# A change to a kernel

A Trainium2 kernel in Tile. Each change is traced through the code before it is run; then its result is given, and at the end why.

## The inputs

From the reference program:

~~~python
kernel_name = 'mk_seq_preln_d1_jaxref_r4_d8db09'
~~~

The reference program's inputs, by name, type and shape:

~~~text
L0_attn_x: float32 [8, 1024, 512]
L0_attn_W_to_kv: float32 [128, 512]
L0_attn_W_compress: float32 [64, 128]
L0_attn_ln_gamma: float32 [64]
L0_attn_ln_beta: float32 [64]
L0_attn_W_q_comp: float32 [64, 64]
L0_attn_W_kv_comp: float32 [128, 64]
L0_attn_W_comp2lat: float32 [128, 64]
L0_attn_W_out_res: float32 [512, 128]
L0_attn_b_out_res: float32 [512]
L0_ffn_W1: float32 [2048, 512]
L0_ffn_W2: float32 [512, 2048]
L0_ffn_W3: float32 [2048, 512]
~~~

## The kernel

This version passes the check below. Lines that stand in the diff are not repeated here, as marked.

~~~python
from contextlib import ExitStack
import numpy as np
import concourse.bass as bass
# ... lines 4 to 10 stand in the diff
AF = mybir.ActivationFunctionType
ALU = mybir.AluOpType
# ... lines 13 to 23 stand in the diff
    tc: tile.TileContext,
    x: bass.AP,
    wkv: bass.AP,
    wcT: bass.AP,
    wqkT: bass.AP,
    wv2: bass.AP,
    gam2: bass.AP,
    bet: bass.AP,
    wc2l: bass.AP,
    woutT: bass.AP,
    bout: bass.AP,
    w1t: bass.AP,
    w3t: bass.AP,
    w2t: bass.AP,
    cosd: bass.AP,
    sind: bass.AP,
    maskd: bass.AP,
    hadd: bass.AP,
    out: bass.AP,
):
# ... lines 44 to 310 stand in the diff
        OS = sp.tile([128, 512], F16, tag="QS", name=f"OS{g}", bufs=2)
# ... lines 312 to 427 stand in the diff
        0.133352146, 0.100000001, 0.0749894157, 0.0562341288, 0.0421696492, 0.0316227786,
        0.0237137359, 0.0177827943, 0.0133352149, 0.00999999978, 0.00749894232, 0.00562341325,
        0.00421696482, 0.00316227786, 0.00237137382, 0.00177827943, 0.00133352145, 0.00100000005,
        0.000749894185, 0.000562341302, 0.000421696488, 0.000316227786, 0.000237137385,
        0.00017782794, 0.00013335215], dtype=np.float32)
    fr = (inv[:, None] * np.arange(T, dtype=np.float32)[None, :]).astype(np.float32)
    fr = np.tile(fr.astype(np.float64), (4, 1))
    cos, sin = np.cos(fr).astype(np.float32), np.sin(fr).astype(np.float32)
    mask = np.where(np.arange(128)[None, :] > np.arange(128)[:, None],
                    np.float32(-1e37), np.float32(0)).astype(np.float32)
    h = np.ones((1, 1), np.float32)
    while h.shape[0] < 128:
        h = np.block([[h, h], [h, -h]])
    return cos, sin, mask, h.astype(np.float32)
def kernel(**inputs):
    import concourse.bacc as bacc
    from concourse.bass_utils import run_bass_kernel_spmd
    i = {k.replace("L0_", ""): np.asarray(v) for k, v in inputs.items()}
    wq, wkvc = i["attn_W_q_comp"], i["attn_W_kv_comp"]
    wk, wv = wkvc[0:64], wkvc[64:128]
    perm = np.r_[32:64, 0:32]
    plain = np.concatenate([wq, wk], 0).T
    rot = np.concatenate([wq[perm], wk[perm]], 0).T
    wqkT = np.stack([plain, rot], 1)
    gam = i["attn_ln_gamma"].reshape(64, 1)
    def blocks(w):
        return w.reshape(16, 128, 4, 128).transpose(0, 3, 2, 1).reshape(2048, 512)
    cos, sin, mask, had = _consts()
    arrs = {
        "x": i["attn_x"].reshape(8192, 512),
        "wkv": i["attn_W_to_kv"],
        "wcT": i["attn_W_compress"].T,
        "wqkT": np.concatenate([wqkT, wqkT], 0),
        "wv2": np.concatenate([wv, wv], 1),
        "gam2": np.concatenate([gam, gam], 0),
        "bet": i["attn_ln_beta"].reshape(64, 1),
        "wc2l": i["attn_W_comp2lat"],
        "woutT": i["attn_W_out_res"].T,
        "bout": i["attn_b_out_res"],
        "w1t": blocks(i["ffn_W1"]),
        "w3t": blocks(i["ffn_W3"]),
        "w2t": i["ffn_W2"].T,
        "cosd": cos,
        "sind": sin,
        "maskd": mask,
        "hadd": had,
    }
    arrs = {k: np.ascontiguousarray(v) for k, v in arrs.items()}
    nc = bacc.Bacc("TRN2", target_bir_lowering=False, num_devices=1, dynamic_dma_scratch_size=256)
    args = [nc.dram_tensor(k, v.shape, F32, kind="ExternalInput").ap() for k, v in arrs.items()]
    args.append(nc.dram_tensor("out", (8192, 512), F32, kind="ExternalOutput").ap())
    with tile.TileContext(nc) as tc:
        tile_latent_attn__then__fwht_ffn(tc, *args)
    r = run_bass_kernel_spmd(nc, [arrs], core_ids=[0])
    return r.results[0]["out"].reshape(8, 1024, 512)
~~~

## The check

Each version is built for the chip and then run in the instruction-level simulator with its race detector on. The run must end, and the outputs must be finite and agree with the reference within bounds. A version can fail by a data race, a semaphore race, a deadlock, NaN or inf, wrong values, a read of memory that it has not written, or a refusal by the build. The simulator fills memory that was never written with NaN and refuses most reads of bytes that still belong to an earlier tile. Tile gives a tile its slot at its first write; tiles of one tag take their slots in the order in which the code first writes them, while other ready work may be reordered; a deadlock over slots is found when the kernel is built.

## Change 1, to the kernel above

~~~diff
--- before.py
+++ after.py
@@ -4,7 +4,6 @@
 import concourse.tile as tile
 from concourse import bass_isa, mybir
 from concourse._compat import with_exitstack
-from concourse.masks import make_identity
 F16 = mybir.dt.float16
 F32 = mybir.dt.float32
 I32 = mybir.dt.int32
@@ -13,11 +12,17 @@
 AX = mybir.AxisListType
 T = 1024
 D = 512
-NG = 16
+NB = 8
+NCH = 2
+NP = 8
 EPS = 1e-5
-CW = 16.0
+CW = 64.0
 HK = 2.0 ** -22 / (CW * CW)
 NSC = 16.0
+PRODS = {
+    "P1": (0, 0), "P2": (1, 2), "P3": (6, 12), "P4": (2, 10),
+    "P5": (3, 4), "P6": (4, 6), "P7": (5, 8),
+}
 @with_exitstack
 def tile_latent_attn__then__fwht_ffn(
     ctx: ExitStack,
@@ -44,267 +49,314 @@
     nc = tc.nc
     V, S, G, PE = nc.vector, nc.scalar, nc.gpsimd, nc.tensor
     const = ctx.enter_context(tc.tile_pool(name="const", bufs=1))
-    wp = ctx.enter_context(tc.tile_pool(name="wp", bufs=1))
     sp = ctx.enter_context(tc.tile_pool(name="sp", bufs=1))
-    mm = ctx.enter_context(tc.tile_pool(name="mm", bufs=4, space=bass.MemoryType.PSUM))
-    at = ctx.enter_context(tc.tile_pool(name="at", bufs=4, space=bass.MemoryType.PSUM))
+    ps = ctx.enter_context(tc.tile_pool(name="ps", bufs=1, space=bass.MemoryType.PSUM))
+    dr = ctx.enter_context(tc.tile_pool(name="dr", bufs=1, space=bass.MemoryType.DRAM))
+    def bank(name, which="at", shape=(128, 512), dt=F32):
+        return ps.tile(list(shape), dt, tag=which, name=name, bufs={"mm": 5, "at": 3}[which])
     def ftile(name):
-        return sp.tile([128, 512], F32, tag="f", name=name, bufs=7)
+        return sp.tile([128, 512], F32, tag="f", name=name, bufs=6)
+    def gtile(name):
+        return sp.tile([128, 512], F32, tag="ft", name=name, bufs=10)
+    def tmp(shape, name, dt=F32):
+        return sp.tile(shape, dt, tag="hid", name=name, bufs=16)
     def stile(shape, name, dt=F32):
         return sp.tile(shape, dt, tag="s", name=name, bufs=24)
-    def load(shape, src, name, dt=F32, tmp=False):
-        t = sp.tile(shape, dt, tag="f", name=name, bufs=7) if tmp else const.tile(shape, dt, name=name)
+    def hilo(name):
+        return sp.tile([128, 2, 512], F16, tag="sp", name=name, bufs=4)
+    def load(shape, src, name, keep=False):
+        t = const.tile(shape, F32, name=name) if keep else tmp(shape, name)
         nc.sync.dma_start(t, src)
         return t
     xt = {}
-    def load_x(g):
-        for i in range(4):
-            r = g * 512 + i * 128
-            xt[g, i] = sp.tile([128, D], F32, tag="xy", name=f"x{g}_{i}", bufs=9)
-            nc.sync.dma_start(xt[g, i], x[r : r + 128, :])
-    load_x(0)
-    ident = const.tile([128, 128], F16, name="ident")
-    make_identity(nc, ident)
-    wkv_sb = load([128, D], wkv, "wkv_sb", tmp=True)
-    wcT_sb = load([128, 64], wcT, "wcT_sb", tmp=True)
-    wqkT_sb = load([128, 2, 128], wqkT, "wqkT_sb", tmp=True)
-    wv2_sb = load([64, 128], wv2, "wv2_sb", tmp=True)
+    def load_x(b, half):
+        for i in range(4 * half, 4 * half + 4):
+            r = b * T + i * 128
+            xt[b, i] = sp.tile([128, D], F32, tag="xy", name=f"x{b}_{i}", bufs=16)
+            nc.sync.dma_start(xt[b, i], x[r : r + 128, :])
+    load_x(0, 0)
+    wkv_sb = load([128, D], wkv, "wkv_sb")
+    wcT_sb = load([128, 64], wcT, "wcT_sb")
+    wqkT_sb = load([128, 2, 128], wqkT, "wqkT_sb")
+    wv2_sb = load([64, 128], wv2, "wv2_sb")
     gam_sb = load([128, 1], gam2, "gam_sb")
     bet_sb = load([64, 1], bet, "bet_sb")
-    wc2l_sb = load([128, 64], wc2l, "wc2l_sb", tmp=True)
-    cos_sb = load([128, T], cosd, "cos_sb")
-    sin_sb = load([128, T], sind, "sin_sb")
-    mask_sb = load([128, 128], maskd, "mask_sb")
-    had_sb = load([128, 128], hadd, "had_sb")
+    wc2l_sb = load([128, 64], wc2l, "wc2l_sb")
+    load_x(0, 1)
+    wo = load([128, D], woutT, "wo")
+    bo = load([128, D], bout.partition_broadcast(128), "bo")
+    cos_sb = load([128, T], cosd, "cos_sb", True)
+    sin_sb = load([128, T], sind, "sin_sb", True)
+    mask_sb = load([128, 128], maskd, "mask_sb", True)
+    had_sb = load([128, 128], hadd, "had_sb", True)
     nhalf = const.tile([128, 4], F32, name="nhalf")
     V.memset(nhalf, -0.5)
+    phalf = const.tile([128, 2], F32, name="phalf")
+    V.memset(phalf, 0.5)
     ones = const.tile([128, 1], F32, name="ones")
     V.memset(ones, 1.0)
-    def pow2_scale(mx, c, name, n=1):
+    def pow2_scale(mx, c, name, n=1, root=False):
         red = stile([128, n], f"{name}_red")
         G.partition_all_reduce(red, mx, 128, bass_isa.ReduceOp.max)
-        V.tensor_scalar(red, red, 2.0 ** -30, None, ALU.max)
+        V.tensor_scalar(red, red, 2.0 ** -60 if root else 2.0 ** -30, None, ALU.max)
+        if root:
+            G.tensor_tensor(red, red, phalf[:, 0:n], ALU.pow)
         e = stile([128, n], f"{name}_e")
         V.tensor_scalar(e.bitcast(I32), red.bitcast(I32), 0x7F800000, None, ALU.bitwise_and)
         s = stile([128, n], f"{name}_s")
         V.reciprocal(s, e)
-        if c != 1.0:
-            V.tensor_scalar(s, s, c, None, ALU.mult)
+        V.tensor_scalar(s, s, c, None, ALU.mult)
         return e, s
     def absmax(dst, src):
         V.tensor_reduce(dst, src, AX.X, ALU.max, apply_absolute_value=True)
-    psA = at.tile([128, 256], F32, tag="at", name="psA")
-    for k in range(4):
-        PE.matmul(psA[:, k * 64 : k * 64 + 64], wkv_sb[:, k * 128 : k * 128 + 128], wcT_sb,
-                  start=True, stop=True)
-    mA = stile([128, 1], "mA")
-    absmax(mA, psA)
-    _, sA = pow2_scale(mA, 2.0 ** 13, "sA")
-    aH = const.tile([128, 256], F16, name="aH")
-    aL = const.tile([128, 256], F16, name="aL")
-    S.activation(aH, psA, AF.Copy, scale=sA)
-    V.scalar_tensor_tensor(aL, psA, sA, aH, ALU.mult, ALU.subtract)
-    epc = const.tile([128, 1], F32, name="epc")
-    V.tensor_tensor(epc, sA, sA, ALU.mult)
-    V.tensor_scalar(epc, epc, EPS * 65536.0, None, ALU.mult)
-    wg = ftile("wg")
-    wgv = wg[:, 0:256].rearrange("p (a b) -> p a b", a=2)
-    V.tensor_scalar(wg[:, 0:256], wqkT_sb.rearrange("p a b -> p (a b)"), gam_sb, None, ALU.mult)
-    V.tensor_scalar(wgv[:, 1, 0:32], wgv[:, 1, 0:32], -1.0, None, ALU.mult)
-    V.tensor_scalar(wgv[:, 1, 64:96], wgv[:, 1, 64:96], -1.0, None, ALU.mult)
-    wab = ftile("wab")
-    V.tensor_scalar(wab[:, 0:128], wgv[:, 0, :], 0.0, None, ALU.max)
-    V.tensor_scalar(wab[:, 128:256], wgv[:, 0, :], 0.0, None, ALU.min)
-    V.tensor_tensor(wab[:, 0:128], wab[:, 0:128], wab[:, 128:256], ALU.subtract)
-    wrn = ftile("wrn")
-    wrv = wrn[:, 0:128]
-    V.tensor_copy(wrv, wqkT_sb[:, 1, :])
-    V.tensor_scalar(wrv[:, 0:32], wrv[:, 0:32], -1.0, None, ALU.mult)
-    V.tensor_scalar(wrv[:, 64:96], wrv[:, 64:96], -1.0, None, ALU.mult)
-    psB = at.tile([128, 4], F32, tag="at", name="psB")
-    PE.matmul(psB[:, 0:1], wqkT_sb[0:64, 0, :], bet_sb, start=True, stop=True)
-    PE.matmul(psB[:, 1:2], wrv[0:64, :], bet_sb, start=True, stop=True)
-    PE.matmul(psB[:, 2:3], wab[0:64, 0:128], ones[0:64], start=True, stop=True)
-    rb = stile([128, 4], "rb")
-    V.tensor_copy(rb[:, 0:3], psB[:, 0:3])
-    rbd = stile([128, 1], "rbd")
-    absmax(rbd, rb[:, 0:1])
-    V.scalar_tensor_tensor(rbd, rb[:, 2:3], 8.0, rbd, ALU.mult, ALU.add)
-    _, sQ = pow2_scale(rbd, 2.0 ** 13, "sQ")
-    qbias = const.tile([128, 2], F32, name="qbias")
-    V.tensor_scalar(qbias, rb[:, 0:2], sQ, None, ALU.mult)
-    kap = const.tile([128, 1], F32, name="kap")
-    V.reciprocal(kap, sQ)
-    V.tensor_tensor(kap, kap, kap, ALU.mult)
-    V.tensor_scalar(kap, kap, 0.125, None, ALU.mult)
-    wqs = ftile("wqs")
-    V.tensor_scalar(wqs[:, 0:256], wg[:, 0:256], sQ, 1.0 / NSC, ALU.mult, ALU.mult)
-    qwH = const.tile([128, 2, 128], F16, name="qwH")
-    qwL = const.tile([128, 2, 128], F16, name="qwL")
-    V.tensor_copy(qwH.rearrange("p a b -> p (a b)"), wqs[:, 0:256])
-    V.tensor_tensor(qwL.rearrange("p a b -> p (a b)"), wqs[:, 0:256],
-                    qwH.rearrange("p a b -> p (a b)"), ALU.subtract)
-    wo = ftile("wo")
-    nc.sync.dma_start(wo, woutT)
-    V.tensor_tensor(wo, wo, wkv_sb, ALU.add)
-    psY = at.tile([64, 512], F32, tag="at", name="psY")
-    PE.matmul(psY, wc2l_sb, wo, start=True, stop=True)
-    ysb = ftile("ysb")
-    S.copy(ysb[0:64, :], psY)
-    psM = at.tile([128, 512], F32, tag="at", name="psM")
-    PE.matmul(psM, wv2_sb, ysb[0:64, :], start=True, stop=True)
-    m0 = ftile("m0")
-    S.copy(m0[0:64, :], psM[0:64, :])
-    mg = ftile("mg")
-    V.tensor_scalar(mg, psM, gam_sb, None, ALU.mult)
-    mM = stile([128, 1], "mM")
-    absmax(mM, mg)
-    eM, sM = pow2_scale(mM, 2.0 ** 13, "sM")
-    moH = const.tile([128, 512], F16, name="moH")
-    moL = const.tile([128, 512], F16, name="moL")
-    S.activation(moH, mg, AF.Copy, scale=sM)
-    V.scalar_tensor_tensor(moL, mg, sM, moH, ALU.mult, ALU.subtract)
-    im4 = const.tile([128, 1], F32, name="im4")
-    V.tensor_scalar(im4, eM, 2.0 ** -15, None, ALU.mult)
-    betb = ftile("betb")
-    V.tensor_copy(betb[0:64, 0:128], bet_sb.broadcast_to([64, 128]))
-    psb = at.tile([128, 512], F32, tag="at", name="psb")
-    PE.matmul(psb, betb[0:64, 0:128], m0[0:64, :], start=True, stop=True)
-    bo = ftile("bo")
-    nc.sync.dma_start(bo, bout.partition_broadcast(128))
-    brow = const.tile([128, 512], F32, name="brow")
-    V.tensor_tensor(brow, psb, bo, ALU.add)
-    def ln_split_T(src, rs, mu, dst, nm):
-        z = ftile(f"z{nm}")
-        V.tensor_scalar(z, src, mu, rs, ALU.subtract, ALU.mult)
-        zs = sp.tile([128, 2, 512], F16, tag="sp", name=f"zs{nm}", bufs=2)
-        S.copy(zs[:, 0, :], z)
-        G.tensor_tensor(zs[:, 1, :], z, zs[:, 0, :], ALU.subtract)
-        pt = at.tile([128, 2, 4, 128], F16, tag="at", name=f"pt{nm}")
-        for hl in range(2):
-            for k in range(4):
-                PE.transpose(pt[:, hl, k, :], zs[:, hl, k * 128 : k * 128 + 128], ident)
-        V.tensor_copy(dst, pt)
+    def setup():
+        o = {}
+        psA = bank("psA", shape=(128, 256))
+        for k in range(4):
+            PE.matmul(psA[:, k * 64 : k * 64 + 64], wkv_sb[:, k * 128 : k * 128 + 128], wcT_sb,
+                      start=True, stop=True)
+        mA = stile([128, 1], "mA")
+        absmax(mA, psA)
+        _, sA = pow2_scale(mA, 2.0 ** 13, "sA")
+        o["aH"] = const.tile([128, 256], F16, name="aH")
+        o["aL"] = const.tile([128, 256], F16, name="aL")
+        S.activation(o["aH"], psA, AF.Copy, scale=sA)
+        V.scalar_tensor_tensor(o["aL"], psA, sA, o["aH"], ALU.mult, ALU.subtract)
+        epc = const.tile([128, 1], F32, name="epc")
+        V.tensor_tensor(epc, sA, sA, ALU.mult)
+        V.tensor_scalar(epc, epc, EPS * 65536.0, None, ALU.mult)
+        o["epc"] = epc
+        wg = tmp([128, 256], "wg")
+        wgv = wg.rearrange("p (a b) -> p a b", a=2)
+        wrv = tmp([128, 128], "wrv")
+        V.tensor_copy(wrv, wqkT_sb[:, 1, :])
+        for c in (0, 64):
+            V.tensor_scalar(wrv[:, c : c + 32], wrv[:, c : c + 32], -1.0, None, ALU.mult)
+        V.tensor_scalar(wgv[:, 0, :], wqkT_sb[:, 0, :], gam_sb, None, ALU.mult)
+        V.tensor_scalar(wgv[:, 1, :], wrv, gam_sb, None, ALU.mult)
+        wab = tmp([128, 256], "wab")
+        V.tensor_scalar(wab[:, 0:128], wgv[:, 0, :], 0.0, None, ALU.max)
+        V.tensor_scalar(wab[:, 128:256], wgv[:, 0, :], 0.0, None, ALU.min)
+        V.tensor_tensor(wab[:, 0:128], wab[:, 0:128], wab[:, 128:256], ALU.subtract)
+        psB = bank("psB", shape=(128, 4))
+        PE.matmul(psB[:, 0:1], wqkT_sb[0:64, 0, :], bet_sb, start=True, stop=True)
+        PE.matmul(psB[:, 1:2], wrv[0:64, :], bet_sb, start=True, stop=True)
+        PE.matmul(psB[:, 2:3], wab[0:64, 0:128], ones[0:64], start=True, stop=True)
+        rb = stile([128, 4], "rb")
+        V.tensor_copy(rb[:, 0:3], psB[:, 0:3])
+        rbd = stile([128, 1], "rbd")
+        absmax(rbd, rb[:, 0:1])
+        V.scalar_tensor_tensor(rbd, rb[:, 2:3], 8.0, rbd, ALU.mult, ALU.add)
+        _, sQ = pow2_scale(rbd, 2.0 ** 13, "sQ")
+        o["qbias"] = const.tile([128, 2], F32, name="qbias")
+        V.tensor_scalar(o["qbias"], rb[:, 0:2], sQ, None, ALU.mult)
+        kap = const.tile([128, 1], F32, name="kap")
+        V.reciprocal(kap, sQ)
+        V.tensor_tensor(kap, kap, kap, ALU.mult)
+        V.tensor_scalar(kap, kap, 0.125, None, ALU.mult)
+        o["kap"] = kap
+        wqs = tmp([128, 256], "wqs")
+        V.tensor_scalar(wqs, wg, sQ, 1.0 / NSC, ALU.mult, ALU.mult)
+        o["qwH"] = const.tile([128, 2, 128], F16, name="qwH")
+        o["qwL"] = const.tile([128, 2, 128], F16, name="qwL")
+        V.tensor_copy(o["qwH"].rearrange("p a b -> p (a b)"), wqs)
+        V.tensor_tensor(o["qwL"].rearrange("p a b -> p (a b)"), wqs,
+                        o["qwH"].rearrange("p a b -> p (a b)"), ALU.subtract)
+        V.tensor_tensor(wo, wo, wkv_sb, ALU.add)
+        psY = bank("psY", shape=(64, 512))
+        PE.matmul(psY, wc2l_sb, wo, start=True, stop=True)
+        ysb = tmp([64, 512], "ysb")
+        S.copy(ysb, psY)
+        psM = bank("psM")
+        PE.matmul(psM, wv2_sb, ysb, start=True, stop=True)
+        m0 = tmp([64, 512], "m0")
+        S.copy(m0, psM[0:64, :])
+        mg = tmp([128, 512], "mg")
+        V.tensor_scalar(mg, psM, gam_sb, None, ALU.mult)
+        mM = stile([128, 1], "mM")
+        absmax(mM, mg)
+        eM, sM = pow2_scale(mM, 2.0 ** 13, "sM")
+        o["moH"] = const.tile([128, 512], F16, name="moH")
+        o["moL"] = const.tile([128, 512], F16, name="moL")
+        S.activation(o["moH"], mg, AF.Copy, scale=sM)
+        V.scalar_tensor_tensor(o["moL"], mg, sM, o["moH"], ALU.mult, ALU.subtract)
+        o["im4"] = const.tile([128, 1], F32, name="im4")
+        V.tensor_scalar(o["im4"], eM, 2.0 ** -15, None, ALU.mult)
+        betb = tmp([64, 128], "betb")
+        V.tensor_copy(betb, bet_sb.broadcast_to([64, 128]))
+        psb = bank("psb")
+        PE.matmul(psb, betb, m0, start=True, stop=True)
+        o["brow"] = const.tile([128, 512], F32, name="brow")
+        V.tensor_tensor(o["brow"], psb, bo, ALU.add)
+        return o
     def ln_stats(tiles, nm):
         st = stile([128, 4, 6], f"st{nm}")
-        mv = stile([128, 4, 2], f"mv{nm}")
+        mv = const.tile([128, 4, 2], F32, tag=f"mv{nm[0]}", name=f"mv{nm}", bufs=3)
         for i, tl in enumerate(tiles):
             V.bn_stats(st[:, i, :], tl)
             V.bn_aggr(mv[:, i, :], st[:, i, :])
         v4 = stile([128, 4], f"v4{nm}")
         V.tensor_scalar(v4, mv[:, :, 1], EPS, 2.0 ** -16, ALU.add, ALU.mult)
-        rs = stile([128, 4], f"rs{nm}")
+        rs = const.tile([128, 4], F32, tag=f"rs{nm[0]}", name=f"rs{nm}", bufs=3)
         G.tensor_tensor(rs, v4, nhalf, ALU.pow)
         return mv, rs
-    KH, KL, N2, zT = {}, {}, {}, {}
-    def attention(g):
-        half = g % 2
-        if g + 1 < NG:
-            load_x(g + 1)
-        xs = [xt[g, i] for i in range(4)]
+    KH, KL, N2, LN2 = {}, {}, {}, {}
+    def attention(b, half, which="at"):
+        g = f"{b}_{half}"
+        xs = [xt[b, 4 * half + i] for i in range(4)]
         mv, rs = ln_stats(xs, f"a{g}")
-        pc = at.tile([128, 4, 64], F32, tag="at", name=f"pc{g}")
-        for i in range(4):
-            z1 = sp.tile([128, 2, 4, 128], F16, tag="tp", name=f"z1{g}_{i}", bufs=3)
-            ln_split_T(xs[i], rs[:, i : i + 1], mv[:, i, 0:1], z1, f"a{g}_{i}")
-            G.tensor_tensor(xs[i], xs[i], brow, ALU.add)
+        yield
+        pc = None
+        z1s = {}
+        def tpt(name):
+            if which == "mm":
+                return tmp([128, 2, 4, 128], name, F16)
+            return sp.tile([128, 2, 4, 128], F16, tag="tp", name=name, bufs=3)
+        def cproj(i):
             n = 0
             for k in range(4):
-                for zz, ww in ((0, aH), (1, aH), (0, aL)):
-                    PE.matmul(pc[:, i, :], z1[:, zz, k, :], ww[:, k * 64 : k * 64 + 64],
+                for zz, ww in ((0, c["aH"]), (1, c["aH"]), (0, c["aL"])):
+                    PE.matmul(pc[:, i, :], z1s[i][:, zz, k, :], ww[:, k * 64 : k * 64 + 64],
                               start=(n == 0), stop=(n == 11))
                     n += 1
+        for i in range(6):
+            if i == 2:
+                pc = bank(f"pc{g}", which, (128, 4, 64))
+            if i >= 2:
+                cproj(i - 2)
+            if i < 4:
+                z = ftile(f"z{g}_{i}")
+                V.tensor_scalar(z, xs[i], mv[:, i, 0:1], rs[:, i : i + 1], ALU.subtract, ALU.mult)
+                zs = hilo(f"zs{g}_{i}")
+                S.copy(zs[:, 0, :], z)
+                G.tensor_tensor(zs[:, 1, :], z, zs[:, 0, :], ALU.subtract)
+                G.tensor_tensor(xs[i], xs[i], c["brow"], ALU.add)
+                z1s[i] = tpt(f"z1{g}_{i}")
+                nc.sync.dma_start_transpose(z1s[i].rearrange("p a b c -> p (a b) c"),
+                                            zs.rearrange("p a b -> p (a b)"))
+            yield
         st = stile([128, 4, 6], f"stc{g}")
         mc = stile([128, 4, 2], f"mvc{g}")
         for i in range(4):
             V.bn_stats(st[:, i, :], pc[:, i, :])
             V.bn_aggr(mc[:, i, :], st[:, i, :])
         vc = stile([128, 4], f"vc{g}")
-        V.tensor_scalar(vc, mc[:, :, 1], epc, NSC ** -2, ALU.add, ALU.mult)
+        V.tensor_scalar(vc, mc[:, :, 1], c["epc"], NSC ** -2, ALU.add, ALU.mult)
         rc = stile([128, 4], f"rc{g}")
         G.tensor_tensor(rc, vc, nhalf, ALU.pow)
-        nT = sp.tile([128, 512], F16, tag="nT", name=f"nT{g}", bufs=1)
-        pn = at.tile([128, 512], F16, tag="at", name=f"pn{g}")
+        yield
+        nT = sp.tile([128, 4, 128], F16, tag="nT", name=f"nT{g}", bufs=1)
+        n2 = sp.tile([128, 4, 128], F16, tag="n2", name=f"n2{g}", bufs=3)
         for i in range(4):
             nf = sp.tile([128, 64], F32, tag="nf", name=f"nf{g}_{i}", bufs=3)
             V.tensor_scalar(nf, pc[:, i, :], mc[:, i, 0:1], rc[:, i : i + 1], ALU.subtract, ALU.mult)
-            n2 = sp.tile([128, 128], F16, tag="n2", name=f"n2{g}_{i}", bufs=12)
-            V.tensor_copy(n2[:, 0:64], nf)
-            V.tensor_tensor(n2[:, 64:128], nf, n2[:, 0:64], ALU.subtract)
-            N2[half * 4 + i] = n2
-            PE.transpose(pn[:, i * 128 : i * 128 + 128], n2, ident)
-        S.copy(nT, pn)
+            V.tensor_copy(n2[:, i, 0:64], nf)
+            V.tensor_tensor(n2[:, i, 64:128], nf, n2[:, i, 0:64], ALU.subtract)
+        N2[half] = n2
+        nc.sync.dma_start_transpose(nT, n2.rearrange("p a b -> p (a b)"))
+        yield
+        yield
+        pqs = []
+        for r in range(2):
+            pq = bank(f"pq{g}_{r}", which)
+            rhs = nT.rearrange("p a b -> p (a b)")
+            PE.matmul(pq, c["qwH"][:, r, :], rhs, start=True, stop=False)
+            PE.matmul(pq, c["qwL"][:, r, :], rhs, start=False, stop=True)
+            pqs.append(pq)
         qk = []
         for r, tab in ((0, cos_sb), (1, sin_sb)):
-            pq = at.tile([128, 512], F32, tag="at", name=f"pq{g}_{r}")
-            PE.matmul(pq, qwH[:, r, :], nT, start=True, stop=False)
-            PE.matmul(pq, qwL[:, r, :], nT, start=False, stop=True)
             q = ftile(f"q{g}_{r}")
-            V.scalar_tensor_tensor(q, pq, qbias[:, r : r + 1], tab[:, half * 512 : half * 512 + 512],
-                                   ALU.add, ALU.mult)
+            V.scalar_tensor_tensor(q, pqs[r], c["qbias"][:, r : r + 1],
+                                   tab[:, half * 512 : half * 512 + 512], ALU.add, ALU.mult)
             qk.append(q)
+        yield
         G.tensor_tensor(qk[0], qk[0], qk[1], ALU.add)
         q = qk[0]
         QS = sp.tile([128, 512], F16, tag="QS", name=f"QS{g}", bufs=2)
-        kh = sp.tile([128, 512], F16, tag="K", name=f"kh{g}", bufs=6)
-        kl = sp.tile([128, 512], F16, tag="K", name=f"kl{g}", bufs=6)
+        kh = sp.tile([128, 512], F16, tag="K", name=f"kh{g}", bufs=5)
+        kl = sp.tile([128, 512], F16, tag="K", name=f"kl{g}", bufs=5)
         KH[half], KL[half] = kh, kl
+        S.copy(kh[64:128, :], q[64:128, :])
         S.copy(QS[0:64, :], q[0:64, :])
-        S.copy(kh[64:128, :], q[64:128, :])
+        V.tensor_tensor(kl[64:128, :], q[64:128, :], kh[64:128, :], ALU.subtract)
         V.tensor_tensor(QS[64:128, :], q[0:64, :], QS[0:64, :], ALU.subtract)
-        V.tensor_tensor(kl[64:128, :], q[64:128, :], kh[64:128, :], ALU.subtract)
         V.tensor_copy(kh[0:64, :], kh[64:128, :])
         V.tensor_copy(kl[0:64, :], kl[64:128, :])
-        po = at.tile([128, 512], F32, tag="at", name=f"po{g}")
+        yield
         ssum = stile([128, 4, 2], f"ss{g}")
-        for i in range(4):
+        po = None
+        live = {}
+        def scores(i):
             qi = QS[:, i * 128 : i * 128 + 128]
             chunks = [(0, 4), (1, i + 1)] if half else [(0, i + 1)]
             nm = stile([128, 2], f"nm{g}_{i}")
             pss = []
             for ci, (kk, nb) in enumerate(chunks):
                 w = nb * 128
-                ps = at.tile([128, 512], F32, tag="at", name=f"ps{g}_{i}_{ci}")
-                PE.matmul(ps[:, 0:w], qi, KH[kk][:, 0:w], start=True, stop=False)
-                PE.matmul(ps[:, 0:w], qi, KL[kk][:, 0:w], start=False, stop=True)
+                p = bank(f"ps{g}_{i}_{ci}", which)
+                PE.matmul(p[:, 0:w], qi, KH[kk][:, 0:w], start=True, stop=False)
+                PE.matmul(p[:, 0:w], qi, KL[kk][:, 0:w], start=False, stop=True)
                 if ci == len(chunks) - 1:
-                    V.tensor_tensor(ps[:, w - 128 : w], ps[:, w - 128 : w], mask_sb, ALU.add)
-                V.tensor_reduce(nm[:, ci : ci + 1], ps[:, 0:w], AX.X, ALU.max, negate=True)
-                pss.append(ps)
+                    V.tensor_tensor(p[:, w - 128 : w], p[:, w - 128 : w], mask_sb, ALU.add)
+                V.tensor_reduce(nm[:, ci : ci + 1], p[:, 0:w], AX.X, ALU.max, negate=True)
+                pss.append(p)
             bm = stile([128, 1], f"bm{g}_{i}")
             if len(chunks) == 2:
-                V.scalar_tensor_tensor(bm, nm[:, 0:1], nm[:, 1:2], kap, ALU.min, ALU.mult)
+                V.scalar_tensor_tensor(bm, nm[:, 0:1], nm[:, 1:2], c["kap"], ALU.min, ALU.mult)
             else:
-                V.tensor_tensor(bm, nm[:, 0:1], kap, ALU.mult)
-            nblk = sum(c[1] for c in chunks)
-            j = 0
+                V.tensor_tensor(bm, nm[:, 0:1], c["kap"], ALU.mult)
+            pf = []
             for ci, (kk, nb) in enumerate(chunks):
                 w = nb * 128
                 p = ftile(f"p{g}_{i}_{ci}")
-                S.activation(p[:, 0:w], pss[ci][:, 0:w], AF.Exp, bias=bm, scale=kap,
+                S.activation(p[:, 0:w], pss[ci][:, 0:w], AF.Exp, bias=bm, scale=c["kap"],
                              accum_out=ssum[:, i, ci : ci + 1])
-                ph = sp.tile([128, 2, 512], F16, tag="sp", name=f"ph{g}_{i}_{ci}", bufs=2)
+                pf.append((kk, nb, p))
+            live[i] = pf
+        def probs(i):
+            res = []
+            for ci, (kk, nb, p) in enumerate(live[i]):
+                w = nb * 128
+                ph = hilo(f"ph{g}_{i}_{ci}")
                 V.tensor_scalar(ph[:, 0, 0:w], p[:, 0:w], 4096.0, None, ALU.mult)
                 V.scalar_tensor_tensor(ph[:, 1, 0:w], p[:, 0:w], 4096.0, ph[:, 0, 0:w],
                                        ALU.mult, ALU.subtract)
-                pp = at.tile([128, 4, 2, 128], F16, tag="at", name=f"pp{g}_{i}_{ci}")
-                for b in range(nb):
+                pT = tpt(f"pT{g}_{i}_{ci}")
+                if nb == 4:
+                    nc.sync.dma_start_transpose(pT.rearrange("p a b c -> p (a b) c"),
+                                                ph.rearrange("p a b -> p (a b)"))
+                else:
                     for hl in range(2):
-                        PE.transpose(pp[:, b, hl, :], ph[:, hl, b * 128 : b * 128 + 128], ident)
-                pT = sp.tile([128, 4, 2, 128], F16, tag="tp", name=f"pT{g}_{i}_{ci}", bufs=3)
-                S.copy(pT[:, 0:nb], pp[:, 0:nb])
-                for b in range(nb):
+                        nc.sync.dma_start_transpose(pT[:, hl, 0:nb], ph[:, hl, 0:w])
+                res.append((kk, nb, pT))
+            live[i] = res
+        def av(i):
+            nblk = sum(e[1] for e in live[i])
+            j = 0
+            for kk, nb, pT in live[i]:
+                for bk in range(nb):
                     for hl in range(2):
-                        PE.matmul(po[:, i * 128 : i * 128 + 128], N2[kk * 4 + b], pT[:, b, hl, :],
+                        PE.matmul(po[:, i * 128 : i * 128 + 128], N2[kk][:, bk, :], pT[:, hl, bk, :],
                                   start=(j == 0), stop=(j == 2 * nblk - 1))
                         j += 1
+        for i in range(4):
+            scores(i)
+            yield
+            if i >= 1:
+                if i == 1:
+                    po = bank(f"po{g}", which)
+                av(i - 1)
+            probs(i)
+            yield
+        yield
+        av(3)
         rsc = stile([128, 4], f"rsc{g}")
         if half:
             V.tensor_tensor(rsc, ssum[:, :, 0], ssum[:, :, 1], ALU.add)
             V.reciprocal(rsc, rsc)
         else:
             V.reciprocal(rsc, ssum[:, :, 0])
-        V.tensor_scalar(rsc, rsc, im4, None, ALU.mult)
+        V.tensor_scalar(rsc, rsc, c["im4"], None, ALU.mult)
         ot = ftile(f"ot{g}")
         S.copy(ot[0:64, :], po[64:128, :])
         V.tensor_tensor(ot[0:64, :], ot[0:64, :], po[0:64, :], ALU.add)
@@ -312,116 +364,345 @@
         S.activation(OS[0:64, :], ot[0:64, :], AF.Copy, scale=2.0 ** -14)
         V.scalar_tensor_tensor(OS[64:128, :], ot[0:64, :], 2.0 ** -14, OS[0:64, :],
                                ALU.mult, ALU.subtract)
+        yield
         for i in range(4):
-            pf = at.tile([128, 512], F32, tag="at", name=f"pf{g}_{i}")
-            PE.matmul(pf, OS[:, i * 128 : i * 128 + 128], moH, start=True, stop=False)
-            PE.matmul(pf, OS[:, i * 128 : i * 128 + 128], moL, start=False, stop=True)
+            pf = bank(f"pf{g}_{i}", which)
+            PE.matmul(pf, OS[:, i * 128 : i * 128 + 128], c["moH"], start=True, stop=False)
+            PE.matmul(pf, OS[:, i * 128 : i * 128 + 128], c["moL"], start=False, stop=True)
             V.scalar_tensor_tensor(xs[i], pf, rsc[:, i : i + 1], xs[i], ALU.mult, ALU.add)
-        mv, rs = ln_stats(xs, f"f{g}")
-        zt = sp.tile([128, 2, 4, 512], F16, tag="zT", name=f"zT{g}", bufs=2)
+            if i % 2:
+                yield
+        LN2[b, half] = ln_stats(xs, f"f{g}")
+        yield
+    zc = {}
+    def zcgen(b):
+        zc[b] = sp.tile([128, 2, 14, 512], F16, tag="zc", name=f"zc{b}", bufs=1)
         for i in range(4):
-            ln_split_T(xs[i], rs[:, i : i + 1], mv[:, i, 0:1],
-                       zt[:, :, :, i * 128 : i * 128 + 128], f"f{g}_{i}")
-        zT[g] = zt
-    w13, a1, iv, w2, hid = {}, {}, {}, {}, {}
-    def prep13(h):
-        ms = stile([128, 2], f"ms{h}")
-        raw = []
-        for m, wt in enumerate((w1t, w3t)):
-            r = ftile(f"wr{h}_{m}")
+            za, zb = ftile(f"za{b}_{i}"), ftile(f"zb{b}_{i}")
+            for half, z in ((0, za), (1, zb)):
+                mv, rs = LN2[b, half]
+                V.tensor_scalar(z, xt[b, 4 * half + i], mv[:, i, 0:1], rs[:, i : i + 1],
+                                ALU.subtract, ALU.mult)
+            ta, tb = ftile(f"ta{b}_{i}"), ftile(f"tb{b}_{i}")
+            lo_, hi_ = slice(0, 256), slice(256, 512)
+            V.tensor_tensor(ta[:, lo_], zb[:, lo_], za[:, lo_], ALU.subtract)
+            G.tensor_tensor(tb[:, lo_], zb[:, hi_], zb[:, lo_], ALU.subtract)
+            V.tensor_tensor(ta[:, hi_], zb[:, hi_], ta[:, lo_], ALU.subtract)
+            V.tensor_tensor(tb[:, hi_], za[:, hi_], ta[:, hi_], ALU.subtract)
+            yield
+            for n, (src, kb, nk) in enumerate(((za, 0, 4), (ta, 4, 4), (tb, 8, 4), (zb, 12, 2))):
+                h = hilo(f"zs{b}_{i}_{n}")
+                w = nk * 128
+                sv = src[:, 512 - w : 512]
+                S.copy(h[:, 0, 0:w], sv)
+                (G if n % 2 else V).tensor_tensor(h[:, 1, 0:w], sv, h[:, 0, 0:w], ALU.subtract)
+                for hl in range(2):
+                    nc.sync.dma_start_transpose(
+                        zc[b][:, hl, kb : kb + nk, i * 128 : i * 128 + 128], h[:, hl, 0:w])
+                if n == 1:
+                    yield
+            yield
+    wd = {(p, m): dr.tile([128, 3584], F16, name=f"wd{p}_{m}") for p in range(NP) for m in range(2)}
+    wsb = {}
+    gs = {}
+    def wtile(b, p, m):
+        wsb[b, p, m] = sp.tile([128, 2, 7, 2, 128], F16, tag="w13", name=f"w{b}_{p}_{m}", bufs=3)
+        return wsb[b, p, m]
+    def load_w(b, p, m):
+        w = wtile(b, p, m)
+        nc.sync.dma_start(w.rearrange("p a b c d -> p (a b c d)"), wd[p, m])
+    def wscale():
+        ss = const.tile([128, 2, 16], F32, name="wss")
+        for h in range(16):
+            for m, wt in enumerate((w1t, w3t)):
+                r = gtile(f"wn{h}_{m}")
+                nc.sync.dma_start(r, wt[h * 128 : h * 128 + 128, :])
+                S.activation(r, r, AF.Square, accum_out=ss[:, m, h : h + 1])
+                if m:
+                    yield
+        mx = stile([128, 2], "wmx")
+        for m in range(2):
+            V.tensor_reduce(mx[:, m : m + 1], ss[:, m, :], AX.X, ALU.max)
+        e, s = pow2_scale(mx, CW, "ws", 2, root=True)
+        gs["s"] = const.tile([128, 2], F32, name="gs_s")
+        V.tensor_copy(gs["s"], s)
+        gs["a1"] = const.tile([128, 1], F32, name="gs_a1")
+        V.tensor_scalar(gs["a1"], e[:, 0:1], 1.0 / (512.0 * CW), None, ALU.mult)
+        gs["iv"] = const.tile([128, 1], F32, name="gs_iv")
+        V.tensor_scalar(gs["iv"], e[:, 0:1], e[:, 1:2], 32.0, ALU.mult, ALU.mult)
+        yield
+    def prep13(p, m):
+        wt = (w1t, w3t)[m]
+        alloc = gtile if p == 0 else ftile
+        r0, r1 = alloc(f"wr{p}_{m}_0"), alloc(f"wr{p}_{m}_1")
+        for j, r in enumerate((r0, r1)):
+            h = 2 * p + j
             nc.sync.dma_start(r, wt[h * 128 : h * 128 + 128, :])
-            absmax(ms[:, m : m + 1], r)
-            raw.append(r)
-        e, s = pow2_scale(ms, CW, f"w{h}", 2)
-        for m in range(2):
-            wt = wp.tile([128, 2, 4, 128], F16, name=f"w{h}_{m}")
-            hi, lo = (wt[:, j].rearrange("p a b -> p (a b)") for j in range(2))
-            S.activation(hi, raw[m], AF.Copy, scale=s[:, m : m + 1])
-            V.scalar_tensor_tensor(lo, raw[m], s[:, m : m + 1], hi, ALU.mult, ALU.subtract)
-            w13[h, m] = wt
-        a1[h] = const.tile([128, 1], F32, name=f"a1_{h}")
-        V.tensor_scalar(a1[h], e[:, 0:1], 1.0 / (512.0 * CW), None, ALU.mult)
-        iv[h] = const.tile([128, 1], F32, name=f"iv_{h}")
-        V.tensor_scalar(iv[h], e[:, 0:1], e[:, 1:2], 32.0, ALU.mult, ALU.mult)
-    def ffn1(g, h):
-        ps = []
-        for m in range(2):
-            p = mm.tile([128, 512], F32, tag="mm", name=f"gu{g}_{h}_{m}", bufs=4)
-            n = 0
-            for k in range(4):
-                for a, b in ((0, 0), (0, 1), (1, 0)):
-                    PE.matmul(p, w13[h, m][:, a, k, :], zT[g][:, b, k, :],
-                              start=(n == 0), stop=(n == 11))
-                    n += 1
-            ps.append(p)
-        t = ftile(f"t{g}_{h}")
-        S.activation(t, ps[0], AF.Tanh, scale=a1[h])
-        V.scalar_tensor_tensor(t, t, 1.0, ps[0], ALU.add, ALU.mult)
-        V.scalar_tensor_tensor(t, ps[1], HK, t, ALU.mult, ALU.mult)
-        hd = sp.tile([128, 2, 512], F16, tag="hid", name=f"hid{g}_{h}", bufs=17)
-        S.copy(hd[:, 0, :], t)
-        G.tensor_tensor(hd[:, 1, :], t, hd[:, 0, :], ALU.subtract)
-        hid[g, h] = hd
+        yield
+        yield
+        sa = alloc(f"wsa{p}_{m}")
+        w = wtile(0, p, m)
+        hi, lo = (w[:, j].rearrange("p a b c -> p (a b c)") for j in range(2))
+        s = gs["s"][:, m : m + 1]
+        def split(src, o, n):
+            S.activation(hi[:, o : o + n], src, AF.Copy, scale=s)
+            V.scalar_tensor_tensor(lo[:, o : o + n], src, s, hi[:, o : o + n], ALU.mult, ALU.subtract)
+        G.tensor_tensor(sa[:, 0:256], r1[:, 0:256], r1[:, 256:512], ALU.add)
+        split(r0, 0, 512)
+        yield
+        G.tensor_tensor(sa[:, 256:512], sa[:, 0:256], r0[:, 0:256], ALU.subtract)
+        split(r1[:, 256:512], 512, 256)
+        yield
+        G.tensor_tensor(r1[:, 0:256], r0[:, 0:256], r1[:, 0:256], ALU.subtract)
+        V.tensor_tensor(r1[:, 256:512], r0[:, 256:512], sa[:, 256:512], ALU.subtract)
+        split(sa, 768, 512)
+        yield
+        split(r1, 1280, 512)
+        nc.sync.dma_start(wd[p, m], w.rearrange("p a b c d -> p (a b c d)"))
+        yield
+    w2 = {}
     iw2 = const.tile([128, 1], F32, name="iw2")
     def prep2():
         cur = {}
         for h in range(16):
-            r = ftile(f"w2r{h}")
+            r = gtile(f"w2r{h}")
             nc.sync.dma_start(r, w2t[h * 128 : h * 128 + 128, :])
-            p = mm.tile([128, 512], F32, tag="mm", name=f"hd{h}", bufs=4)
+            p = bank(f"hd{h}", "mm")
             PE.matmul(p, had_sb, r, start=True, stop=True)
-            cur[h] = wp.tile([128, 512], F32, tag="w2", name=f"w2a{h}", bufs=18)
+            cur[h] = sp.tile([128, 512], F32, tag="w2", name=f"w2a{h}", bufs=17)
             S.copy(cur[h], p)
+            yield
         for lv in range(4):
             d = 1 << lv
-            nxt = {}
+            n = 0
             for h in range(16):
                 if h & d:
                     continue
-                for o, op in ((h, ALU.add), (h + d, ALU.subtract)):
-                    nxt[o] = wp.tile([128, 512], F32, tag="w2", name=f"w2b{lv}_{o}", bufs=18)
-                    e = V if (h ^ (h >> 1) ^ (o >> lv)) & 1 else G
-                    e.tensor_tensor(nxt[o], cur[h], cur[h + d], op)
-            cur = nxt
-        mw = stile([128, 16], "mw")
+                t = gtile(f"w2b{lv}_{h}")
+                e = V if n % 3 == 2 else G
+                n += 1
+                e.tensor_tensor(t, cur[h], cur[h + d], ALU.add)
+                e.tensor_tensor(cur[h + d], cur[h], cur[h + d], ALU.subtract)
+                S.copy(cur[h], t)
+                yield
+        mw = const.tile([128, 16], F32, name="mw")
         for h in range(16):
-            V.tensor_scalar(cur[h], cur[h], iv[h], None, ALU.mult)
             absmax(mw[:, h : h + 1], cur[h])
+            if h % 4 == 3:
+                yield
         m1 = stile([128, 1], "m1")
         V.tensor_reduce(m1, mw, AX.X, ALU.max)
-        e, s = pow2_scale(m1, 2.0 ** 13, "sw2")
-        V.tensor_scalar(iw2, e, 2.0 ** -13 / float(np.sqrt(2048.0)), None, ALU.mult)
+        e, s0 = pow2_scale(m1, 2.0 ** 13, "sw2")
+        V.tensor_scalar(iw2, e, gs["iv"], 2.0 ** -13 / float(np.sqrt(2048.0)), ALU.mult, ALU.mult)
+        s = const.tile([128, 1], F32, name="sw2k")
+        V.tensor_copy(s, s0)
+        yield
         for h in range(16):
-            w2[h] = wp.tile([128, 2, 512], F16, tag="w2", name=f"w2f{h}", bufs=18)
+            w2[h] = sp.tile([128, 2, 512], F16, tag="w2", name=f"w2f{h}", bufs=17)
             S.activation(w2[h][:, 0, :], cur[h], AF.Copy, scale=s)
             V.scalar_tensor_tensor(w2[h][:, 1, :], cur[h], s, w2[h][:, 0, :], ALU.mult, ALU.subtract)
-    def ffn2(g):
-        for i in range(4):
-            p = mm.tile([128, 512], F32, tag="mm", name=f"o{g}_{i}", bufs=4)
-            n = 0
-            for h in range(16):
-                for a, b in ((0, 0), (0, 1), (1, 0)):
-                    PE.matmul(p, hid[g, h][:, a, i * 128 : i * 128 + 128], w2[h][:, b, :],
-                              start=(n == 0), stop=(n == 47))
+            if h % 2:
+                yield
+    hid = {}
+    tg = {}
+    later = []
+    def tick():
+        for e in list(later):
+            e[0] -= 1
+        for e in list(later):
+            if e[0] <= 0:
+                later.remove(e)
+                e[1]()
+    def prod(u, nm, bk, start):
+        wi, kb = PRODS[nm]
+        w, z = wsb[u["b"], u["p"], u["m"]], zc[u["b"]]
+        n = 0
+        for k in range(2):
+            for a, q in ((0, 0), (0, 1), (1, 0)):
+                PE.matmul(bk, w[:, a, wi, k, :], z[:, q, kb + k, :],
+                          start=(start and n == 0), stop=(n == 5), skip_group_check=True)
+                n += 1
+    def consume(u, ab, src):
+        b, p = u["b"], u["p"]
+        nm = f"{b}_{p}_{ab}"
+        if u["m"] == 0:
+            t = gtile(f"t{nm}")
+            S.activation(t, src, AF.Tanh, scale=gs["a1"])
+            V.scalar_tensor_tensor(t, t, 1.0, src, ALU.add, ALU.mult)
+            tg[ab, p] = t
+        else:
+            t = tg.pop((ab, p))
+            V.scalar_tensor_tensor(t, src, HK, t, ALU.mult, ALU.mult)
+            hd = sp.tile([128, 2, 512], F16, tag="hid", name=f"hid{nm}", bufs=16)
+            S.copy(hd[:, 0, :], t)
+            G.tensor_tensor(hd[:, 1, :], t, hd[:, 0, :], ALU.subtract)
+            hid[b, p, ab] = hd
+    def p4(u):
+        prod(u, "P4", u["X"], False)
+        later.append([1, lambda: consume(u, "21", u["X"])])
+    def p3(u):
+        prod(u, "P3", u["Z"], False)
+        V.tensor_tensor(u["s2"], u["s2"], u["Z"], ALU.add)
+        later.append([1, lambda: consume(u, "12", u["s2"])])
+    def run_unit(u, prev):
+        nm = f"{u['b']}_{u['p']}_{u['m']}"
+        u["X"] = bank(f"X{nm}", "mm")
+        prod(u, "P1", u["X"], True)
+        s1 = gtile(f"s1{nm}")
+        S.copy(s1, u["X"])
+        yield
+        Y = bank(f"Y{nm}", "mm")
+        prod(u, "P2", Y, True)
+        V.tensor_tensor(s1, s1, Y, ALU.add)
+        later.append([2, lambda: consume(u, "11", s1)])
+        yield
+        if prev:
+            p4(prev)
+            yield
+        prod(u, "P6", u["X"], False)
+        u["s2"] = gtile(f"s2{nm}")
+        S.copy(u["s2"], u["X"])
+        yield
+        u["Z"] = bank(f"Z{nm}", "mm")
+        prod(u, "P5", u["Z"], True)
+        yield
+        if prev:
+            p3(prev)
+            yield
+        prod(u, "P7", u["X"], False)
+        s3 = gtile(f"s3{nm}")
+        S.copy(s3, u["X"])
+        V.tensor_tensor(s3, s3, u["Z"], ALU.add)
+        later.append([2, lambda: consume(u, "22", s3)])
+        yield
+    acc = {}
+    def f2_part(b, i, pairs, first, last):
+        if first:
+            acc[i] = bank(f"o{b}_{i}_{pairs[0]}", "mm")
+        hf = i // 4
+        c0 = (i % 4) * 128
+        n, tot = 0, 6 * len(pairs)
+        for p in pairs:
+            for hb in range(2):
+                h = hid[b, p, "%d%d" % (hb + 1, hf + 1)]
+                for a, q in ((0, 0), (0, 1), (1, 0)):
+                    PE.matmul(acc[i], h[:, a, c0 : c0 + 128], w2[2 * p + hb][:, q, :],
+                              start=(first and n == 0), stop=(last and n == tot - 1))
                     n += 1
-            y = xt[g, i]
-            V.scalar_tensor_tensor(y, p, iw2, y, ALU.mult, ALU.add)
-            r = g * 512 + i * 128
+    def f2_done(b, i, final):
+        y = xt[b, i]
+        V.scalar_tensor_tensor(y, acc[i], iw2, y, ALU.mult, ALU.add)
+        if final:
+            r = b * T + i * 128
             nc.sync.dma_start(out[r : r + 128, :], y)
-    attention(0)
-    for g in range(NG):
-        if g == 0:
-            for h in range(16):
-                prep13(h)
-                ffn1(0, h)
-            prep2()
-            attention(1)
-        else:
-            if g + 1 < NG:
-                attention(g + 1)
-            for h in range(16):
-                ffn1(g, h)
-        ffn2(g)
+    def f2(b, ch, u):
+        pr = list(range(ch * NP // NCH, (ch + 1) * NP // NCH))
+        final = ch == NCH - 1
+        f2_part(b, 0, pr[:2], True, False)
+        yield
+        p4(u)
+        yield
+        f2_part(b, 0, pr[2:-1], False, False)
+        yield
+        p3(u)
+        yield
+        for i in (1, 2):
+            f2_part(b, i, pr[:2], True, False)
+            yield
+            f2_part(b, i, pr[2:-1], False, False)
+            yield
+        for i in range(3):
+            f2_part(b, i, pr[-1:], False, True)
+            f2_done(b, i, final)
+            yield
+        for i in range(3, 8):
+            f2_part(b, i, pr[:2], True, False)
+            yield
+            f2_part(b, i, pr[2:], False, True)
+            f2_done(b, i, final)
+            yield
+    def drain(it):
+        if it is not None:
+            for _ in it:
+                pass
+    def chain(*its):
+        for it in its:
+            yield from it
+    def att_next(b):
+        load_x(b, 0)
+        yield
+        yield
+        yield from attention(b, 0)
+        load_x(b, 1)
+        yield
+        yield
+        yield from attention(b, 1)
+    with tc.manual_schedule():
+        c = setup()
+        a0, a1 = attention(0, 0, "mm"), attention(0, 1, "at")
+        wsc = wscale()
+        w2p = prep2()
+        next(a0)
+        next(a0)
+        more = True
+        while more:
+            more = False
+            for it in (a0, a1, wsc, w2p, w2p):
+                if next(it, 0) is None:
+                    more = more or it in (a0, a1, wsc)
+        drain(wsc)
+        units = [(b, ch, p, m) for b in range(NB) for ch in range(NCH)
+                 for p in range(ch * NP // NCH, (ch + 1) * NP // NCH) for m in range(2)]
+        preps = {0: prep13(0, 0)}
+        z = zcgen(0)
+        more = True
+        while more:
+            more = False
+            for it in (z, preps[0], w2p):
+                if next(it, 0) is None:
+                    more = more or it is not w2p
+        drain(preps[0])
+        prev = None
+        side = None
+        n = 0
+        for q, (b, ch, p, m) in enumerate(units):
+            first = p % (NP // NCH) == 0 and m == 0
+            lastu = (p + 1) % (NP // NCH) == 0 and m == 1
+            if first and ch == (1 if b == 0 else 0):
+                drain(side)
+                side = att_next(b + 1) if b + 1 < NB else None
+            pre = None
+            if q + 1 < len(units) and units[q + 1][0] == 0:
+                pre = prep13(*units[q + 1][2:4])
+            if q + 2 < len(units) and units[q + 2][0] > 0:
+                nb, _, np_, nm_ = units[q + 2]
+                load_w(nb, np_, nm_)
+            u = {"b": b, "p": p, "m": m}
+            for _ in run_unit(u, prev):
+                tick()
+                n += 1
+                if pre is not None:
+                    next(pre, None)
+                if b == 0 and ch == 0:
+                    next(w2p, None)
+                    next(w2p, None)
+                if side is not None and (b == 0 or n % 2):
+                    next(side, None)
+            drain(pre)
+            prev = u
+            if lastu:
+                if b == 0 and ch == 0:
+                    drain(w2p)
+                if ch == NCH - 1:
+                    drain(side)
+                    side = zcgen(b + 1) if b + 1 < NB else None
+                for _ in f2(b, ch, u):
+                    tick()
+                    if side is not None:
+                        next(side, None)
+                while later:
+                    tick()
+                prev = None
 def _consts():
     inv = np.array([
         1.0, 0.749894202, 0.562341332, 0.421696514, 0.316227764, 0.237137362, 0.177827939,
~~~

### Trace

1. Hunks in order.
- `make_identity` import and `ident` removed.
- `NB=8`, `NCH=2`, `NP=8`, `CW` 16→64, `PRODS` table.
- Pools: one PSUM pool `ps` (tags `mm` 5, `at` 3), DRAM pool `dr`. SBUF tags `f` 6, `ft` 10, `hid` 16 (shared with `tmp`), `sp` 4, `xy` 16.
- `pow2_scale` gains `root`; setup moves into `setup()`.
- `attention` becomes a generator; PE transposes become `dma_start_transpose`; `K` 5, `n2` 3.
- New `zcgen`, `wscale`, `prep13` (DRAM `wd`, tag `w13` 3), in-place `prep2` (`w2` 17), Strassen units, `f2`.
- Interleaving driver under `tc.manual_schedule()`.

2. SBUF bytes per partition.
- `f` 12288, `ft` 20480, `hid` 32768, `sp` 8192, `xy` 32768, `tp` 6144, `zc` 2·14·512·2=28672, `w13` 3·7168=21504, `w2` 34816, `K` 5120. Subtotal 202752.
- `QS` 2048, `nT` 1024, `n2` 3072, `nf` 768, `s` 24·96=2304. Subtotal 211968.
- const: cos/sin 8192, mask/had 1024, `aH/aL` 1024, `qwH/qwL` 1024, `moH/moL` 2048, `brow` 2048, giving 227328.
- Small tiles at 32-byte padding: about 12·32, `wss` 128, `mw` 64, `mv`/`rs` 12·32, about 960. Total about 228300.
- The limit is a little under 229376−256, about 229000, so about 700 bytes remain. It fits narrowly; exact padding is not fixed by the printed lines. PSUM: 5+3=8 banks.

3. Tag `hid` in setup: 9 loads plus `wg, wrv, wab, wqs, ysb, m0, mg`=16. `betb` is the 17th; `wkv_sb` had its last read earlier, at `wo + wkv_sb`, so a slot is free.

4. Opening interleave, `a0` on `mm`, `a1` on `at`.
- `a0` yield count: stats 1, loop 2–7, stats 8, `nT` written at 9, empty yield 10, `pq` reads `nT` at 11. `a0` leads by 2 and goes first in a round.
- With r rounds, `a0` is at r+2. It reads `nT` in round 9, and `a1` writes `nT` (bufs 1) later in round 9, so the slot is released first.
- `KH[0]` is set at `a0` step 12 (round 10); `a1` scores at step 13, round 13.
- `QS` 2 slots: `OS` of `a0` (step 22) needs QS0, last read at step 19. `OS` of `a1` at round 22 takes QS1, last read at round 19.
- `at` for `a1`: `pc` is read last at step 9; `pq0, pq1` follow; scores take two banks while `po` holds one, and both are released by the Exp in the same step. Three suffice if a tag takes any free slot.
- `mm` for `a0`: `po` plus `ps`, plus `hd{h}` drained at once by `S.copy`.

5. Tag `tp` (3) for half 1: `probs(0)` writes two `pT`. At i=1, `av(0)` is issued before `probs(1)`, so at most two are live. For `z1`, `cproj(i-2)` precedes the write of `z1[i]`. Tag `f` (6) holds at most two `p` per stream plus `q0, q1`; `zcgen` holds 4 beside a `prep13(0,0)` that uses `ft`. Later `prep13` holds 3 `f` tiles, and the side attention at most 2 or 3. Six are enough.

6. `mm` in `run_unit`. At entry prev X and prev Z are live. New X and Y make 4. `p4(prev)` queues the consume one tick later, which is the yield right after, freeing prev X. Z makes X, Z, prev Z. In `f2`: X, Z, `acc0`; X and Z are freed by `p4`, `p3`; `acc0..2` make 3.

7. Accumulating after a stop: X receives P1 (`start`), then P6, P7, P4 without start. The Trainium skill, PSUM, states that the stop flag leaves the written-bits set and that a synchronised read mid-group is allowed. Each `mm` tile fills its own bank, so no foreign start clears X.

8. Algebra (Winograd). Weights A: k columns 0:256 and 256:512, rows r0, r1. `wi` 0=A11, 1=A12, 2=A22, 3=S1=A21+A22, 4=S2=S1−A11, 5=S3=A11−A21, 6=S4=A12−S2. Offsets 0, 512, 768, 1280 match.
- Z: B11=za lo (kb0), B21=za hi (kb2), B12=zb lo, B22=zb hi (kb12).
- T1=B12−B11 (kb4), T2=B22−T1 (kb6), T3=B22−B12 (kb8), kb10=B21−T2.
- C11=P1+P2. C12=P1+P6+P5+P3: `s2` is P1+P6, and Z=P5+P3 after `s3` has read Z. C22=P1+P6+P7+P5. C21=P1+P6+P7+A22(B21−T2).
- All four match the standard form; `hid` key `hb+1, hf+1` pairs with `w2[2p+hb]`.

9. Range. Row norm scaled by `s` lies in [64,128). z is scaled by 256 with norm 256·22.6=5793; T2 sums three elements, far under 65504 for typical data.
- `a1=e/(512·CW)` gives tanh(g/2). t=2·silu·(256CW/e1)·u·(256CW/e3)·HK = silu·u·2^-5/(e1·e3), undone by `iv=32·e1·e3`, now folded into `iw2`.
- Magnitudes: bound |ps|≤128·5793=7.4e5; 2·5.5e11·2^-34=64. Typical |ps| about 2.5e4 gives t about 0.07. The hi part is normal and the lo part about 3e-5, subnormal with step 6e-8, so relative error is near 1e-6. Acceptable.

10. Tags `hid` and `ft` in units. One chunk has 4 pairs·4=16 `hid` tiles, all read in `f2` before the next chunk writes. The last "21" and "12" are consumed by the ticks after `p4(u)` and `p3(u)`, before `pr[-1:]` looks them up. `tg["21",p]` is set during the m=1 unit and popped in the next; order holds. `ft`: up to 3 `t` plus `s1, s2, s3`, prev `s2`, plus the three tiles of `prep13(0,1)` in the first unit. Count at an m=0 unit: old t21, t12, prev `s2`, `s1`; t21 is freed at `p4`; then t11, `s2`, and so on; peak about 7 of 10.

11. Tag `w13` (3). For b>0 at unit q: prev (q−1) is still read by `p4`/`p3`, q and q+1 are loaded, and `load_w` for q+2 is a fourth tile. Does it deadlock? The DMA is issued on the sync queue before the matmuls that release slot q−1. Those matmuls need only loaded weights, `zc`, PSUM banks and ScalarE/VectorE consumes. Sync DMAs queued behind it are side transposes and `load_x`. In unit q up to `p3(prev)` (sixth yield), the side advances about three steps. `cproj` waits on a `z1` transpose issued two side steps earlier, about four ticks, so both can fall inside one unit: transpose at tick 1, `cproj` at tick 5, `p3(prev)` in segment 6.
- Units have 7 yields; with `n % 2` the side steps at ticks 1,3,5,7 or 2,4,6, alternating.
- At ticks 1,3,5: a transpose at tick 1 sits behind `load_w(q+2)` on sync; `cproj` or `pq` (two steps after `nT`) is issued on PE at tick 5, before `p3(prev)` in segment 6. `av` is the same: `probs(i)` then `scores(i+1)` then `av(i)`, also two steps.
- The cycle: `load_w` waits for `p3(prev)`, which stands behind `cproj` on PE, which waits for the transpose, which stands behind `load_w`. The Trainium skill, TensorE, states that matmuls run in program order, and its DMA page puts waits on the issuing sequencer.
- For b=0 the loads start at q=14, where `side` steps every tick; at q=14 slots hold w13, w14, w15 is being written by `pre` after w16's load, so w15's first write also waits for w13's release, with ScalarE `split` at tick 3 ahead of `S.copy(s2)` and the consume that frees banks. In fact w16 takes the slot of w12 (free), and w15 at tick 3 is the fourth, waiting on `p3(prev)`. ScalarE blocks; `S.copy(u["s2"], X)` of the current unit follows it, but `p3(prev)` needs only P6, P5 (bank Z: X, prev X, prev Z, Y freed, so free) on PE. That one resolves unless side matmuls intervene: side at q=14 runs every tick, and its `av` or `pq` depends on ScalarE Exp issued after the blocked `split`.

12. Remaining: `xy` 16 holds two batches; `zc` bufs 1 is written by `zcgen` during `f2` after `p3(u)`, while `za` reads `xt[b+1]`. `wd` is written before `load_w` reads it.

13. Weighing. Arithmetic, space and banks close. The open fault is step 11: a fourth `w13` tile issued ahead of the reads that release its slot, with cross-queue dependencies in between. It is a cycle if `manual_schedule` keeps issue order per engine; how it treats a slot wait is not in the printed lines, and deferring the load would avoid it. The forecast is a slot deadlock found at build, ahead of the narrow space margin.

Verdict before the run: it deadlocks (chance of passing: 36 in 100).

### Result

The version deadlocked.

~~~text
DeadlockException: Deadlock detected!
Tile w0_7_1_3301 (needed by I-3303, InstActivation from kernel.py::448) is waiting for a slot of tag 'w13' of pool 'sp' (bufs=3); all of that tag's slots are held by w0_6_1_2960, w0_7_0_3130, w1_0_0_3233.
If the tiles on a line above must be live at the same time, raise bufs= for their tag or give some of them another tag.
  line 760, in kernel: with tile.TileContext(nc) as tc:
~~~

## Trying a fix

Step 11 found it: in unit 14 `w1_0_0` is written before `w0_7_1`, while `w0_6_1` and `w0_7_0` are live and `p3(prev)` is still to come. Each load must follow `p3(prev)`. `zcgen` likewise writes the single `zc` slot before `p3(u)`.

~~~diff
--- before.py
+++ after.py
@@ -377,4 +377,6 @@
     zc = {}
     def zcgen(b):
+        yield
+        yield
         zc[b] = sp.tile([128, 2, 14, 512], F16, tag="zc", name=f"zc{b}", bufs=1)
         for i in range(4):
@@ -675,7 +677,4 @@
             if q + 1 < len(units) and units[q + 1][0] == 0:
                 pre = prep13(*units[q + 1][2:4])
-            if q + 2 < len(units) and units[q + 2][0] > 0:
-                nb, _, np_, nm_ = units[q + 2]
-                load_w(nb, np_, nm_)
             u = {"b": b, "p": p, "m": m}
             for _ in run_unit(u, prev):
@@ -690,4 +689,7 @@
                     next(side, None)
             drain(pre)
+            if q + 2 < len(units) and units[q + 2][0] > 0:
+                nb, _, np_, nm_ = units[q + 2]
+                load_w(nb, np_, nm_)
             prev = u
             if lastu:
~~~

After a unit's loop the weights of q-1 have had their last read, so q, q+1 and q+2 fill exactly three slots. Across a chunk end, `f2` frees the last unit's weights before the next load. The two empty steps put the first `zc` transposes after `p3(u)`; `zcgen` then takes about 15 of 21 steps. No bytes are added. What remains is arithmetic that no run has yet tested. Chance of passing: 68 in 100.

The patched version passed the check.

The build and the check now pass, which confirms that three `w13` slots suffice once each load follows the unit's loop; the patched version was not run on a chip. The patch cures the fault. The load is now issued after the unit's loop instead of at its head; right after `p3(prev)` in `run_unit` would be another place, which was not tried. The two yields in `zcgen` are not proven necessary; they issue its work two steps later.

## Why change 1 failed

The deciding rule is the check's: a tile gets a slot at its first write, and that write waits until a slot is free. The wait never ends if the release stands behind the write itself. Two holders are read again later still, so only the release by `p3(prev)` can help.

The message does not name the closing edge. It is likely this, if `manual_schedule` keeps issue order per engine. The side stream made 5+5·7=40 steps before q=14, so tick 3 also issues `probs(0)` of `attention(1,1)`, whose VectorE writes of `ph` queue behind the blocked `lo` write of `split`. `av(0)` on tick 5 needs the resulting `pT`, and P3 follows `av(0)` on TensorE, where the Trainium skill, TensorE, keeps matmuls in program order.

Before the change each `w13` tile stayed resident in `wp`, with no rotation.

On a chip. The build stops while the instructions are being ordered, so no program exists and nothing reaches a chip.

The trace in hindsight. Step 11 decided it: its q=14 count gives exactly the three holders and the waiting `split`. Its leading cycle, with `load_w` waiting at b>0, comes later; the patched version's move of the load removes that too.

False steps:
- Step 11, "`av` or `pq` depends on ScalarE Exp issued after the blocked `split`": `av(0)` uses the Exp of tick 2; the link is VectorE `probs(0)`, and `pq` ran in q=13.
- Step 11, "Units have 7 yields": a chunk's first unit has 5.
- Step 11, `split` at tick 3 "ahead of ... the consume that frees banks": `tick()` runs before `next(pre, None)`, so the consume that frees prev X is issued ahead of `split`.
- Step 12, `zc` written "after `p3(u)`": in the failing version `zcgen` issues its first transposes into `zc[b+1]` on tick 2 of `f2`, and `p3(u)` comes in segment 4. The patched version moves them to tick 4.
- Step 9, "bound |ps|≤128·5793": `wss` sums along a tile partition, 4 k-values by 128 hidden units, not along a weight row.

Step 13 rested on unprinted `manual_schedule` behaviour, step 2 on guessed padding. The patched version settles space and range for these inputs.

To carry over. When a prefetch into a rotating tag is issued ahead of a unit, count the live tiles at every trip, also the one where the producer changes (here in-kernel preparation to DRAM reload), including a previous tile whose last read is deferred into the current unit. Follow every engine queue that the blocked first write stalls.
